# A change to a kernel

A Trainium2 kernel in raw Bass. Each change is traced through the code before it is run; then its result is given, and at the end why.

## The inputs

From the reference program:

~~~python
kernel_name = 'mk_seq_postln_d2_jaxref_r8_17c5dd'
~~~

The reference program's inputs, by name, type and shape:

~~~text
L0_attn_x: float32 [4, 512, 128]
L0_attn_Wq: float32 [128, 128]
L0_attn_bq: float32 [128]
L0_attn_Wk: float32 [128, 32]
L0_attn_bk: float32 [32]
L0_attn_Wv: float32 [128, 32]
L0_attn_bv: float32 [32]
L0_attn_ln_g: float32 [128]
L0_attn_ln_b: float32 [128]
L0_attn_Wo: float32 [128, 128]
L0_attn_bo: float32 [128]
L0_ffn_gate_w: float32 [8, 128]
L0_ffn_w1: float32 [8, 128, 704]
L0_ffn_w2: float32 [8, 704, 128]
L0_ffn_w3: float32 [8, 128, 704]
L1_attn_Wq: float32 [128, 64]
L1_attn_Wk: float32 [128, 64]
L1_attn_Wv: float32 [128, 128]
L1_ffn_W1: float32 [128, 512]
L1_ffn_b1: float32 [512]
L1_ffn_quantum_phases: float32 [512]
L1_ffn_quantum_weights_real: float32 [512]
L1_ffn_quantum_weights_imag: float32 [512]
L1_ffn_W2: float32 [512, 128]
L1_ffn_b2: float32 [128]
~~~

## The kernel

This version passes the check below. Parts that the changes do not touch are left out, as marked.

~~~python
from contextlib import ExitStack
import numpy as np
import concourse.bass as bass
from concourse import mybir
FP32 = mybir.dt.float32
FP32R = mybir.dt.float32r
BF16 = mybir.dt.bfloat16
I32 = mybir.dt.int32
ALU = mybir.AluOpType
ACT = mybir.ActivationFunctionType
AX = mybir.AxisListType
P = 128
B, S, D = 4, 512, 128
NT = S // P
H, G, HD = 4, 4, 8
NH = H * G
KV = H * HD
PARTS = 3
TERMS = PARTS * PARTS
ROWS = 96
E, FF0 = 4, 704
FULL = FF0 // P
TAIL = FF0 - FULL * P
NM = E * FF0 // P
DQ = 64
FF1 = 512
NF = FF1 // P
EPS = 1e-5
NEG = -1e30
SCALE0 = float(HD) ** -0.5
SCALE1 = float(DQ) ** -0.5
TWO_PI = 2.0 * np.pi
PI_C1 = 6.28125
PI_C2 = float(np.float32(TWO_PI - PI_C1))
TURN = float(np.nextafter(np.float32(TWO_PI), np.float32(0)))
ROUND = 1.5 * 2.0 ** 23
RSQRT_SEED = float(0x5F3759DF)
MAX_GROUPS = [(qt, h0, hn) for qt, hn in ((0, 4), (1, 2), (2, 1), (3, 1)) for h0 in range(0, NH, 2 * hn)]
UNITS = [[(0, h, 0, 0), (3, h, 512, 384), (1, h, 640, 128)] for h in range(H)]
UNITS.append([(2, h, 256 * h, 256) for h in range(H)])
NU = len(UNITS)
PLACE = {(kb, h): (u, col, q0) for u, unit in enumerate(UNITS) for kb, h, col, q0 in unit}
DOWN_BANKS = (5, 6, 7, 4)
# ... lines 44 to 49 left out
EXPERT_TILES = [[FULL * e + j for j in range(FULL)] + [E * FULL + e // 2] for e in range(E)]
W_TURNS = 10
N_FRONT = 35
N_BACK = 51
X1, S1, T1, V1, A1 = (6, 8, 10), (11, 12, 17), (14, 15, 19), (15, 16), (12, 13, 18)
FILL = (8, 3, 0, 0, 8)
SIN_AT = 3
TAIL_FILL = (16, 3, 3, 2, 4, 4, 14, 6, 8)
DOWN_PIECES = NT * E * 2
DOWN_EARLY = 21
LN_STAGES = 12
X3_EARLY = 3
OUT_AT = 14
N_VEC = 4 * NF + E + 4
def tiles_of(dst, src):
    pairs = [(dst[:, 0:E * FULL, :].rearrange("p (e n) c -> p e (n c)", e=E), src[:, :, 0:FULL * P])]
    for m in range(E // 2):
        pairs.append((dst[:, E * FULL + m, :].rearrange("p (e c) -> p e c", e=2),
                      src[:, 2 * m:2 * m + 2, FULL * P:FF0]))
    return pairs
class Chain:
    def __init__(self, eng, sem, per):
        self.eng, self.sem, self.per = eng, sem, per
    def begin(self, b):
        self.base, self.n = b * self.per, 0
    def mark(self, ins):
        self.n += 1
        ins.then_inc(self.sem, 1)
    def wait(self):
        self.eng.wait_ge(self.sem, self.base + self.n)
    def link(self, ins):
        self.mark(ins)
        self.wait()
    def end(self):
        assert self.n == self.per, (self.n, self.per)
def build(nc, x, Wq0, bq0, Wk0, bk0, Wv0, bv0, ln_g, ln_b, Wo0, bo0, gate_w, w1, w2, w3,
          Wq1, Wk1, Wv1, fW1, fb1, theta, w_real, w_imag, fW2, fb2, out):
    ctx = ExitStack()
    with ctx:
        def sb(name, shape, dt=FP32):
            return ctx.enter_context(nc.sbuf_tensor(name, shape, dt))
        def sem(name):
            return ctx.enter_context(nc.semaphore(name))
# ... lines 93 to 95 left out
        before = sb("before", [P, E, E])
# ... lines 97 to 122 left out
        zT = part_f
        qparts = sb("qparts", [P, PARTS, S], BF16)
        kparts = sb("kparts", [KV, PARTS, S], BF16)
        qstack = sb("qstack", [P, NH, S], BF16)
        kstack = sb("kstack", [P, H, S], BF16)
        vext = sb("vext", [P, NT, H, 32])
        negmax = sb("negmax", [P, NT, NH])
        mrow = sb("mrow", [NH, S])
        mparts = sb("mparts", [NH, PARTS, S], BF16)
        hidT = sb("hidT", [P, NM, S])
        flat = hidT[:].rearrange("p a b -> p (a b)")
        probs = flat[:, 0:2 * NU * 1024].rearrange("p (a u n) -> p a u n", a=2, u=NU)
        stage = flat[:, 0:2 * E * FF0].rearrange("p (w e n) -> p w e n", w=2, e=E)
        uT = sb("uT", [P, G, S])
        rden0 = sb("rden0", [P, NT, NH])
# ... lines 138 to 164 left out
        x3_hi, x3_lo = q1, k1a
        nmax1 = sb("nmax1", [P, 2, NT])
        den1 = sb("den1", [P, 2, NT])
        x3 = sb("x3", [P, NT, D])
        actT = uT
        y = sb("y", [P, NT, D])
        xT = y[:].rearrange("p t d -> p (t d)")
        carry = sb("carry", [P, 1 + G * NU])
        stats = [sb(f"stats{n}", [P, NT, 6]) for n in range(2)]
        mv = [sb(f"mv{n}", [P, NT, 2]) for n in range(2)]
        ln_s = [sb(f"ln_s{n}", [P, 4, NT]) for n in range(2)]
        ps = ctx.enter_context(nc.psum_tensor("ps", [P, 8, 512], FP32))
        q_scr = nc.dram_tensor("q_scr", (PARTS, HD, NH, S), BF16, kind="Internal").ap()
        k_scr = nc.dram_tensor("k_scr", (PARTS, HD, H, S), BF16, kind="Internal").ap()
        w_first = sem("w_first")
        w_in = sem("w_in")
        w_up_in = sem("w_up_in")
        w_down_in = sem("w_down_in")
        w_pool = sem("w_pool")
        w_zero = sem("w_zero")
        w_dve = sem("w_dve")
        w_act = sem("w_act")
        w_hi = sem("w_hi")
        w_lo = sem("w_lo")
        w_pe = sem("w_pe")
        x_in = sem("x_in")
        x_res = sem("x_res")
        qk_out = sem("qk_out")
        qk_in = sem("qk_in")
        m_in = sem("m_in")
        y_out = sem("y_out")
        pe_proj = sem("pe_proj")
        pe_max = sem("pe_max")
        pe_mrow = sem("pe_mrow")
        pe_unit = sem("pe_unit")
        pe_av = sem("pe_av")
        pe_o = sem("pe_o")
        pe_tail = sem("pe_tail")
        pe_up = sem("pe_up")
        act_xT = sem("act_xT")
        act_exp = sem("act_exp")
        act_zT = sem("act_zT")
        act_x1T = sem("act_x1T")
        act_gate = sem("act_gate")
        act_silu = sem("act_silu")
        pool_mask = sem("pool_mask")
        dve_part = sem("dve_part")
        act_part = sem("act_part")
        dve_qk = sem("dve_qk")
        dve_max = sem("dve_max")
        dve_mrow = sem("dve_mrow")
        dve_uT = sem("dve_uT")
        dve_o = sem("dve_o")
        dve_z = sem("dve_z")
        dve_wo = sem("dve_wo")
        dve_x1 = sem("dve_x1")
        dve_x1lo = sem("dve_x1lo")
        dve_lg = sem("dve_lg")
        dve_cw = sem("dve_cw")
        dve_hid = sem("dve_hid")
        ch0 = sem("ch0")
        pe_down = sem("pe_down")
        pe_x2 = sem("pe_x2")
        pe_s1 = sem("pe_s1")
        pe_pT = sem("pe_pT")
        pe_av1 = sem("pe_av1")
        pe_x3 = sem("pe_x3")
        pe_h1 = sem("pe_h1")
        pe_y = sem("pe_y")
        act_qk1 = sem("act_qk1")
        act_p1 = sem("act_p1")
        act_x3 = sem("act_x3")
        act_h1 = sem("act_h1")
        act_sin = sem("act_sin")
        act_relu = sem("act_relu")
        pool_x3 = sem("pool_x3")
        dve_y2 = sem("dve_y2")
        dve_x2 = sem("dve_x2")
        dve_x2T = sem("dve_x2T")
        dve_v1 = sem("dve_v1")
        dve_q1 = sem("dve_q1")
        dve_k1 = sem("dve_k1")
        dve_m1 = sem("dve_m1")
        dve_pT = sem("dve_pT")
        dve_r3 = sem("dve_r3")
        dve_x3 = sem("dve_x3")
        dve_x3lo = sem("dve_x3lo")
        dve_ang = sem("dve_ang")
        dve_act = sem("dve_act")
        dve_y = sem("dve_y")
        ch1 = sem("ch1")
        NG = len(MAX_GROUPS)
        NQ = G * NU
        block = ctx.enter_context(nc.Block())
        x_v = x.rearrange("b (t p) d -> b p t d", p=P)
        out_v = out.rearrange("b (t p) d -> b p t d", p=P)
        def row(ap, n):
            return ap.rearrange("(a n) -> a n", a=1).to_broadcast([P, n])
        N_FIRST, N_SMALL = 13, 10
        Z_DOWN, Z_CONST = 2, 8
        def final(b):
            return isinstance(b, int) and b == B - 1
        def bank1(b, n):
            return (5, 6, 0 if final(b) else 5)[n]
        def first(b):
            return isinstance(b, int) and b == 0
        @block.sync
        def _(sp):
            def load(dst, src, done=w_in):
                sp.dma_start(dst, src).then_inc(done, 16)
            def load_x(b):
                if not first(b):
                    sp.wait_ge(x_res, 1 * b)
                sp.dma_start(xin[:], x_v[bass.ds(b, 1)].rearrange("a p t d -> p (a t) d")).then_inc(x_in, 16)
            def restack(b):
                for n, (scr, parts) in enumerate(((q_scr, qparts), (k_scr, kparts))):
                    sp.wait_ge(dve_qk, 2 * b + 1 + n)
                    for a in range(PARTS):
                        sp.dma_start(scr[a].rearrange("d h n -> h d n"), parts[:, a, :]).then_inc(qk_out, 16)
                sp.wait_ge(qk_out, 16 * 2 * PARTS * (b + 1))
                for a in range(PARTS):
                    rows = slice(PARTS * HD * a, PARTS * HD * (a + 1))
                    sp.dma_start(qstack[rows], q_scr[a].rearrange("d h n -> d (h n)").unsqueeze(0)
                                 .to_broadcast([PARTS, HD, NH * S])).then_inc(qk_in, 16)
                sp.dma_start(kstack[0:TERMS * HD], k_scr.rearrange("c d h n -> (c d) (h n)").unsqueeze(0)
                             .to_broadcast([PARTS, PARTS * HD, H * S])).then_inc(qk_in, 16)
            def restack_max(b):
                sp.wait_ge(dve_mrow, 2 * b + 2)
                for a in range(PARTS):
                    sp.dma_start(qstack[ROWS + a:ROWS + a + 1], mparts[:, a, :]).then_inc(m_in, 16)
            def store(b):
                sp.wait_ge(dve_y, 1 * b + 1)
                sp.dma_start(out_v[bass.ds(b, 1)].rearrange("a p t d -> p (a t) d"), y[:]).then_inc(y_out, 16)
            load_x(0)
            sp.wait_ge(w_pool, 1)
            for n, v in enumerate((theta, w_real, w_imag, fb1)):
                load(vec_rows[NF * n:NF * (n + 1), :], v.rearrange("(f p) -> f p", p=P), w_first)
            load(vec_rows[4 * NF:4 * NF + E, :], gate_w[0:E, :], w_first)
            for n, v in enumerate((bq0, ln_g, ln_b, bk0)):
                k = 4 * NF + E + n
                load(vec_rows[k:k + 1, 0:v.shape[0]], v.rearrange("(a n) -> a n", a=1), w_first)
            load(wq0[:], Wq0, w_first)
            load(wk0[:], Wk0, w_first)
            load(wv0[:], Wv0, w_first)
            load(bv_r[:], row(bv0, KV), w_first)
            for w, src in enumerate((w1, w3)):
                sp.dma_start(stage[:, w], src[0:E].rearrange("e d n -> d e n")).then_inc(w_up_in, 16)
            load(bo_r[:], row(bo0, D))
            load(wo0[:], Wo0)
            load(f1[:], fW1)
            load(b2_r[:], row(fb2, D))
            load(wv1[:], Wv1)
            for half in range(2):
                load(wq1[:, half, :], Wq1)
                load(wk1[:, half, :], Wk1)
            load(f2[:], fW2.rearrange("(f p) d -> p f d", p=P))
            sp.wait_ge(w_zero, 2)
            restack(0)
            sp.wait_ge(w_pool, Z_DOWN)
            for e in range(E):
                n0 = e * (FULL + 1)
                sp.dma_start(down[:, n0:n0 + FULL, :],
                             w2[e, 0:FULL * P, :].rearrange("(j p) d -> p j d", p=P)).then_inc(w_down_in, 16)
                p0 = TAIL * (e % 2)
                sp.dma_start(down[p0:p0 + TAIL, n0 + FULL, :], w2[e, FULL * P:, :]).then_inc(w_down_in, 16)
            def element(b, more):
                if more:
                    load_x(b + 1)
                restack_max(b)
                if more:
                    restack(b + 1)
            element(0, True)
            with sp.Fori(1, B - 1) as b:
                element(b, True)
                store(b - 1)
            element(B - 1, False)
            store(B - 2)
            store(B - 1)
            sp.wait_ge(y_out, 16 * B + 1)
        @block.gpsimd
        def _(pool):
            gp = nc.gpsimd
            gp.memset(vec_rows[:], 0.0).then_inc(w_pool, 1)
            gp.memset(down[:, FULL::FULL + 1, :], 0.0).then_inc(w_pool, 1)
            pool.wait_ge(w_pool, 1)
            gp.memset(ident[:], 0.0)
            gp.memset(future_h[:], 0.0)
            gp.memset(before[:], 1.0)
            gp.memset(carry[:], 0.0)
            gp.memset(vext[:], 0.0).then_inc(w_pool, 1)
            pool.wait_ge(w_pool, 3)
            gp.affine_select(out=ident[:], in_=ident[:], compare_op=ALU.not_equal, fill=1.0, base=0,
                             pattern=[[-1, P]], channel_multiplier=1).then_inc(w_pool, 1)
            gp.affine_select(out=future_h[:], in_=future_h[:], compare_op=ALU.is_ge, fill=NEG, base=0,
                             pattern=[[0, 4], [-1, P]], channel_multiplier=1).then_inc(w_pool, 1)
            gp.affine_select(out=before[:], in_=before[:], compare_op=ALU.is_gt, fill=0.0, base=0,
                             pattern=[[1, E], [-1, E]], channel_multiplier=0).then_inc(w_pool, 1)
            gp.memset(vext[:, :, :, HD:HD + 1], 1.0).then_inc(w_pool, 1)
            pool.wait_ge(w_pool, 4)
            gp.tensor_copy(ident_h[:], ident[:]).then_inc(w_pool, 1)
            gp.memset(warm[:, 2:3], 0.0).then_inc(y_out, 1)
            def residual_x(b):
                if first(b):
                    pool.wait_ge(pe_proj, 1)
                else:
                    pool.wait_ge(dve_wo, 1 * b)
                gp.tensor_tensor(xres[:], xin[:], bo_r[:].unsqueeze(1).to_broadcast([P, NT, D]),
                                 ALU.add).then_inc(x_res, 1)
            def masks(b):
                for g in range(G):
                    for u in range(NU):
                        n = NU * g + u
                        pool.wait_ge(act_exp, NQ * b + n + 1)
                        gp.tensor_tensor(carry[:, n + 1:n + 2], carry[:, 0:1], carry[:, 0:1], ALU.add)
                        pr = probs[:, g % 2, u, :]
                        if u < H:
                            spots = [(pr[:, 0:P], [[1, P]]),
                                     (pr[:, 512:512 + 2 * P].rearrange("p (a q) -> p a q", a=2), [[0, 2], [1, P]])]
                        else:
                            spots = [(pr.rearrange("p (a q) -> p a q", a=H)[:, :, 0:P], [[0, H], [1, P]])]
                        for spot, pattern in spots:
                            last = gp.affine_select(out=spot, in_=spot, compare_op=ALU.is_ge, fill=0.0, base=0,
                                                    pattern=pattern, channel_multiplier=-1)
                        last.then_inc(pool_mask, 1)
            def residual_x3(b):
                pool.wait_ge(pe_x3, 1 * b + 1)
                gp.tensor_tensor(x3[:], x3[:], b2_r[:].unsqueeze(1).to_broadcast([P, NT, D]),
                                 ALU.add).then_inc(pool_x3, 1)
            pool.wait_ge(w_in, 16 * N_SMALL)
            residual_x(0)
            for n, (hi, lo) in enumerate(zip(up_hi, up_lo)):
                for k, (dst, src) in enumerate(tiles_of(lo, stage[:, n])):
                    pool.wait_ge(w_hi, 3 * n + k + 1)
                    gp.tensor_tensor(dst, src, tiles_of(hi, stage[:, n])[k][0].bitcast(FP32),
                                     ALU.subtract).then_inc(w_lo, 1)
            pool.wait_ge(w_hi, 7)
            gp.tensor_tensor(f1_lo[:], f1[:], f1_hi[:].bitcast(FP32), ALU.subtract).then_inc(w_lo, 1)
            masks(0)
            residual_x(1)
            with pool.Fori(1, B - 1) as b:
                masks(b)
                residual_x3(b - 1)
                residual_x(b + 1)
            masks(B - 1)
            residual_x3(B - 2)
            residual_x3(B - 1)
        @block.scalar
        def _(act):
            sc = nc.scalar
            def xT_out(b):
                act.wait_ge(pe_proj, 4 * b + 1)
                if not (isinstance(b, int) and b < 3):
                    act.wait_ge(y_out, 16 * (b - 2) + 1)
                sc.activation(xT, ps[:, 0, :], ACT.Copy).then_inc(act_xT, 1)
            def load_table(func, n):
                sc.activation(warm[:, n:n + 1], ident[:, 0:1], func)
            def part(b, which, a):
                dst, src, bias = ((qparts, ps[:, 1, :], bq_c), (kparts, ps[0:KV, 2, :], bk_c[0:KV]))[which]
                if a == 0:
                    act.wait_ge(pe_proj, 4 * b + 2 + which)
                    if which == 0 and not first(b):
                        act.wait_ge(qk_out, 16 * 2 * PARTS * b)
                    sc.activation(dst[:, a, :], src, ACT.Identity, bias=bias).then_inc(act_part, 1)
                else:
                    act.wait_ge(dve_part, 3 * b + 1 + which)
                    sc.activation(dst[:, a, :], rest[which], ACT.Copy).then_inc(act_part, 1)
            def exps(b, n):
                g, u = n // NU, n % NU
                act.wait_ge(pe_unit, NQ * b + n + 1)
                if n == 0 and first(b):
                    act.wait_ge(w_lo, 7)
                if g < 2:
                    if u == 0 and not first(b):
                        act.wait_ge(pe_down, NT * b)
                else:
                    act.wait_ge(pe_av, G * b + g - 1)
                pair = 2 * (n % 2)
                sc.activation(probs[:, g % 2, u, :].rearrange("p (a n) -> p a n", a=2),
                              ps[:, pair:pair + 2, :], ACT.Exp, scale=SCALE0).then_inc(act_exp, 1)
            def zT_out(b):
                act.wait_ge(pe_tail, 4 * b + 1)
                sc.activation(zT[:], ps[:, 7, :], ACT.Identity, bias=lnb_c,
                              scale=lng_c).then_inc(act_zT, 1)
            def x1_hi_out(b):
                act.wait_ge(pe_tail, 4 * b + 3)
                if not first(b):
                    act.wait_ge(pe_up, 2 * NM * b)
                sc.activation(x1_hi[:], ps[:, 7, :], ACT.Copy).then_inc(act_x1T, 1)
            def x1T_out(b):
                act.wait_ge(dve_x1lo, 1 * b + 1)
                sc.activation(x1T[:], ps[:, 7, :], ACT.Copy).then_inc(act_x1T, 1)
            def gate_tanh(b):
                act.wait_ge(dve_lg, 2 * b + 2)
                sc.activation(lgx[:, 3], lgx[:, 2], ACT.Tanh).then_inc(act_gate, 1)
            def silus(b, m):
                act.wait_ge(pe_up, 2 * NM * b + 2 * m + 1)
                if not (first(b) and m < 3):
                    act.wait_ge(dve_hid, NM * b + m - 2)
                sc.activation(silu[:, m % 3, :], ps[:, W1_BANKS[m], :], ACT.Silu).then_inc(act_silu, 1)
            def qk1_out(b):
                act.wait_ge(pe_x2, 4 * b + 2)
                sc.activation(q1[:], ps[:, 6, :], ACT.Copy).then_inc(act_qk1, 1)
                act.wait_ge(pe_x2, 4 * b + 3)
                sc.activation(k1a[:], ps[:, 5, :], ACT.Copy).then_inc(act_qk1, 1)
            def exp1(b, n):
                t0, nt = GROUPS1[n]
                act.wait_ge(dve_m1, NB1 * b + n + 1)
                if n == 2:
                    act.wait_ge(pe_pT, NB1 * b + 1)
                col = 0
                for t in range(t0, t0 + nt):
                    w = (t + 1) * P
                    last = sc.activation(prob1[n][:, col:col + w], ps[:, bank1(b, n), col:col + w], ACT.Exp,
                                         bias=nmax1[:, 1, t:t + 1], scale=SCALE1,
                                         accum_out=den1[:, 0, t:t + 1])
                    col += w
                last.then_inc(act_p1, 1)
            def x3_out(b):
                act.wait_ge(pe_x3, 1 * b + 1)
                sc.activation(x3_hi[:], ps[:, 6, :], ACT.Copy).then_inc(act_x3, 1)
            def hidden1_out(b, f):
                act.wait_ge(pe_h1, NF * b + f + 1)
                sc.activation(actT[:, f, :], ps[:, 5 + f % 2, :], ACT.Identity, bias=fb1_c[:, f:f + 1])
                sc.activation(ang[:, f, :], ps[:, 5 + f % 2, :], ACT.Identity, bias=th[:, 0, f:f + 1],
                              scale=0.1 / TWO_PI).then_inc(act_h1, 1)
            def sines(b, f):
                act.wait_ge(dve_ang, NF * b + f + 1)
                sc.activation(ang[:, f, :], ang[:, f, :], ACT.Sin, scale=TURN).then_inc(act_sin, 1)
            def rectify(b, f):
                act.wait_ge(dve_act, NF * b + f + 1)
                sc.activation(actT[:, f, :], actT[:, f, :], ACT.Relu).then_inc(act_relu, 1)
            xT_out(0)
            act.wait_ge(w_dve, 1)
            for a in range(2):
                for which in range(2):
                    part(0, which, a)
            act.wait_ge(w_dve, W_TURNS)
            sc.activation(th[:, 4:6, :], th[:, 2:4, :], ACT.Sin, scale=TURN).then_inc(w_act, 1)
            act.wait_ge(w_up_in, 32)
            for n, hi in enumerate(up_hi):
                for dst, src in tiles_of(hi, stage[:, n]):
                    sc.activation(dst, src, ACT.Copy).then_inc(w_hi, 1)
            act.wait_ge(w_in, 16 * N_SMALL)
            sc.activation(f1_hi[:], f1[:], ACT.Copy).then_inc(w_hi, 1)
            load_table(ACT.Exp, 1)
            def element(b, more, back):
                prev = b - 1
                for n in range(NQ):
                    exps(b, n)
                    if back and n == X1[1]:
                        qk1_out(prev)
                    for k in range(NB1):
                        if back and A1[k] == n:
                            exp1(prev, k)
                if more:
                    xT_out(b + 1)
                    part(b + 1, 0, 0)
                    part(b + 1, 1, 0)
                zT_out(b)
                load_table(ACT.Silu, 0)
                if back:
                    x3_out(prev)
                if back:
                    hidden1_out(prev, 0)
                    hidden1_out(prev, 1)
                x1_hi_out(b)
                if more:
                    part(b + 1, 0, 1)
                    part(b + 1, 1, 1)
                x1T_out(b)
                if back:
                    hidden1_out(prev, 2)
                    hidden1_out(prev, 3)
                for m in range(NM):
                    if more and m in (1, 2):
                        act.wait_ge(dve_qk, 2 * b + 2 + m)
                    silus(b, m)
                    if back and m == SIN_AT:
                        for f in range(NF):
                            sines(prev, f)
                    if back and 6 <= m < 10:
                        rectify(prev, m - 6)
                    if m == 6:
                        gate_tanh(b)
                load_table(ACT.Exp, 1)
# ... lines 550 to 569 left out
        def _(pe):
            mm, tr = nc.tensor.matmul, nc.tensor.transpose
            def split3(dst, hi, lo, vhi, vlo):
                mm(dst, hi, vhi, start=True, stop=False)
                mm(dst, hi, vlo, start=False, stop=False)
                return mm(dst, lo, vhi, start=False, stop=True)
            def cols(t):
                return slice(t * P, (t + 1) * P)
            def project(b):
                pe.wait_ge(x_in, 16 * b + 16)
                for t in range(NT):
                    last = tr(ps[:, 0, cols(t)], xin[:, t, :], ident[:])
                last.then_inc(pe_proj, 1)
            def project_qk(b):
                pe.wait_ge(act_xT, 1 * b + 1)
                mm(ps[:, 1, :], wq0[:], xT, start=True, stop=True).then_inc(pe_proj, 1)
                mm(ps[0:KV, 2, :], wk0[:], xT, start=True, stop=True).then_inc(pe_proj, 1)
            def project_v(b):
                for t in range(NT):
                    last = mm(ps[:, 3, KV * t:KV * (t + 1)], xT[:, cols(t)], wv0[:], start=True, stop=True)
                last.then_inc(pe_proj, 1)
            def keep_clock(n, bank):
                for _ in range(n):
                    mm(ps[:, bank, 0:P], ident[:], ident[:], start=True, stop=True)
            def scores_for_max(b, j):
                qt, h0, hn = MAX_GROUPS[j]
                n, pair = (qt + 1) * P, 2 * (j % 2)
                if j == 0:
                    pe.wait_ge(qk_in, 16 * (PARTS + 1) * (b + 1))
                if j >= 2:
                    pe.wait_ge(dve_max, NG * b + j - 1)
                elif not first(b):
                    pe.wait_ge(dve_hid, NM * b - 1 + j)
                for k in range(2 * hn):
                    dst = ps[:, pair + k // hn, k % hn * n:(k % hn + 1) * n]
                    mm(dst, qstack[0:ROWS, h0 + k, cols(qt)], kstack[0:ROWS, (h0 + k) % H, 0:n],
                       start=True, stop=False)
                    last = mm(dst[:, qt * P:n], ident_h[:], future_h[:, 0, :], start=False, stop=True)
                last.then_inc(pe_max, 1)
            def transpose_max(b):
                pe.wait_ge(dve_max, NG * (b + 1))
                for t in range(NT):
                    last = tr(ps[0:NH, 0, cols(t)], negmax[:, t, :], ident[:])
                last.then_inc(pe_mrow, 1)
            def exact_unit(b, n):
                g, u = n // NU, n % NU
                pair = 2 * (n % 2)
                if n == 0:
                    pe.wait_ge(m_in, 16 * PARTS * (b + 1))
                if n >= 2:
                    pe.wait_ge(act_exp, NQ * b + n - 1)
                for kb, h, col, q0 in UNITS[u]:
                    n_q = S - q0
                    last = mm(ps[:, pair + col // 512, col % 512:col % 512 + n_q], kstack[:, h, cols(kb)],
                              qstack[:, H * g + h, q0:S], start=True, stop=True)
                last.then_inc(pe_unit, 1)
# ... lines 626 to 642 left out
            def transpose_o(b, t):
                if t == 0:
                    pe.wait_ge(dve_uT, G * (b + 1))
                if t >= 2:
                    pe.wait_ge(dve_o, NT * b + t - 1)
                for g in range(G):
                    last = tr(ps[:, (7, 4)[t % 2], cols(g)], uT[:, g, cols(t)], ident[:])
                last.then_inc(pe_o, 1)
            def transpose_z(b):
                pe.wait_ge(dve_z, 1 * b + 1)
                for t in range(NT):
                    last = tr(ps[:, 7, cols(t)], attn[:, t, :], ident[:])
                last.then_inc(pe_tail, 1)
            def project_out(b):
                pe.wait_ge(act_zT, 1 * b + 1)
                for t in range(NT):
                    last = mm(ps[:, 4, cols(t)], zT[:, cols(t)], wo0[:], start=True, stop=True)
                last.then_inc(pe_tail, 1)
            def transpose_x1(b):
                pe.wait_ge(dve_x1, 1 * b + 1)
                for t in range(NT):
                    last = tr(ps[:, 7, cols(t)], x1[:, t, :], ident[:])
                last.then_inc(pe_tail, 1)
            def gate(b):
                pe.wait_ge(act_x1T, 2 * b + 2)
                for t in range(NT):
                    last = mm(ps[:, 4, E * t:E * (t + 1)], x1T[:, cols(t)], gateT, start=True, stop=True)
                last.then_inc(pe_tail, 1)
# ... lines 671 to 689 left out
            def experts_down(b, n):
                t, e, half = n // (2 * E), n // 2 % E, n % 2
                if n == 0:
                    pe.wait_ge(dve_hid, NM * (b + 1))
                for j in ((0, 1, 2), (3, 4, 5))[half]:
                    last = mm(ps[:, DOWN_BANKS[t], cols(e)], hidT[:, EXPERT_TILES[e][j], cols(t)],
                              down[:, e * (FULL + 1) + j, :], start=(e == 0 and j == 0),
                              stop=(j == FULL), skip_group_check=True)
                if e == E - 1 and half:
                    last.then_inc(pe_down, 1)
# ... lines 700 to 731 left out
            def transpose_p1(b, n):
                t0, nt = GROUPS1[n]
                pe.wait_ge(act_p1, NB1 * b + n + 1)
                for k in range(sum(t + 1 for t in range(t0, t0 + nt))):
                    last = tr(ps[:, bank1(b, n), cols(k)], prob1[n][:, cols(k)], ident[:])
                last.then_inc(pe_pT, 1)
            def values1(b, n):
                t0, nt = GROUPS1[n]
                pe.wait_ge(dve_pT, NB1 * b + n + 1)
                k = 0
                for t in range(t0, t0 + nt):
                    for kb in range(t + 1):
                        last = mm(ps[:, bank1(b, n), cols(t - t0)], probT1[n][:, cols(k)], v1[:, kb, :],
                                  start=(kb == 0), stop=(kb == t))
                        k += 1
                last.then_inc(pe_av1, 1)
            def transpose_x3(b):
                pe.wait_ge(dve_x3, 1 * b + 1)
                for t in range(NT):
                    last = tr(ps[:, 6, cols(t)], x3[:, t, :], ident[:])
                last.then_inc(pe_x3, 1)
            def hidden1(b, f):
                if f == 0:
                    pe.wait_ge(dve_x3lo, 1 * b + 1)
                if f >= 2:
                    pe.wait_ge(act_h1, NF * b + f - 1)
                split3(ps[:, 5 + f % 2, :], f1_hi[:, cols(f)], f1_lo[:, cols(f)],
                       x3_hi[:], x3_lo[:]).then_inc(pe_h1, 1)
            def output1(b, f):
                if f == 0:
                    pe.wait_ge(act_h1, NF * b + 3)
                pe.wait_ge(act_relu, NF * b + f + 1)
                for t in range(NT):
                    last = mm(ps[:, 5, cols(t)], actT[:, f, cols(t)], f2[:, f, :], start=(f == 0 and t == 0),
                              stop=(f == NF - 1), skip_group_check=True)
                if f == NF - 1:
                    last.then_inc(pe_y, 1)
            pe.wait_ge(w_pool, Z_CONST)
            pe.wait_ge(w_first, 16 * N_FIRST)
            tr(ps[:, 5, 0:N_VEC], vec_rows[:], ident[0:N_VEC, 0:N_VEC]).then_inc(w_pe, 1)
# ... lines 772 to 775 left out
            def element(b, more, back):
                prev = b - 1
                for j in range(NG):
                    scores_for_max(b, j)
                    if back and j < DOWN_EARLY:
                        experts_down(prev, j)
                    elif not back:
                        keep_clock(2, 7)
                transpose_max(b)
                if back:
                    for n in range(DOWN_EARLY, DOWN_PIECES):
                        experts_down(prev, n)
                for n in range(NQ):
                    exact_unit(b, n)
                    for step, at in ((project1, X1), (scores1, S1), (transpose_p1, T1), (values1, V1)):
                        for k in range(len(at)):
                            if back and at[k] == n:
                                step(prev, k)
                    if n > NU and 1 <= n % NU <= 3:
                        values(b, n // NU - 1, n % NU - 1)
                values(b, G - 1, 0)
                if back:
                    values1(prev, NB1 - 1)
                values(b, G - 1, 1)
                values(b, G - 1, 2)
                for t in range(NT):
                    transpose_o(b, t)
                if more:
                    project(b + 1)
                    project_qk(b + 1)
                keep_clock(FILL[0], 0)
                transpose_z(b)
                keep_clock(FILL[1], 0)
                project_out(b)
                if back:
                    transpose_x3(prev)
                if more:
                    project_v(b + 1)
                if back:
                    for f in range(3):
                        hidden1(prev, f)
                keep_clock(FILL[2 if back else 4], 0)
                transpose_x1(b)
                if back:
                    hidden1(prev, 3)
                keep_clock(FILL[3], 0)
                if first(b):
                    pe.wait_ge(w_lo, 7)
                for m in range(NM):
                    experts_up(b, m, more, back)
                    if m == 1:
                        gate(b)
                    if back and 9 <= m < 13:
                        output1(prev, m - 9)
                if first(b):
                    pe.wait_ge(w_down_in, 16 * 2 * E)
# ... lines 832 to 838 left out
            for k in range(3):
                project1(B - 1, k)
                keep_clock(TAIL_FILL[1 + k], 1)
            for n, step in enumerate((scores1, transpose_p1, values1)):
                for k in range(NB1):
                    step(B - 1, k)
# ... lines 845 to 853 left out
        def _(dve):
# ... lines 855 to 857 left out
            def per_tile(ap):
                return ap.unsqueeze(2).to_broadcast([P, NT, D])
            def layer_norm(chain, n, src, dst, done, stages=range(LN_STAGES), tiles=range(NT)):
                var, root, r, g = (ln_s[n][:, i, :] for i in range(4))
                for k in stages:
                    if k > 0:
                        chain.wait()
                    if k == 0:
                        for t in tiles:
                            last = ve.bn_stats(stats[n][:, t, :], src[:, t, :])
                        chain.mark(last)
                    elif k == 1:
# ... lines 870 to 888 left out
                    else:
                        for t in range(NT):
                            last = ve.tensor_scalar(dst[:, t, :], src[:, t, :], mv[n][:, t, 0:1],
                                                    root[:, t:t + 1], ALU.subtract, ALU.mult)
                        last.then_inc(done, 1)
            def part_rest(b, which, a):
                dst, src, bias = ((qparts, ps[:, 1, :], bq_c), (kparts, ps[0:KV, 2, :], bk_c[0:KV]))[which]
                work = rest[which]
                dve.wait_ge(act_part, 4 * b + 2 * a - 1 + which)
                if a == 1:
                    ve.scalar_tensor_tensor(work, src, bias, dst[:, 0, :], ALU.add,
                                            ALU.subtract).then_inc(dve_part, 1)
                else:
                    ve.tensor_tensor(dst[:, 2, :], work, dst[:, 1, :], ALU.subtract).then_inc(dve_qk, 1)
            def values_in(b):
                dve.wait_ge(pe_proj, 4 * b + 4)
                if not first(b):
                    dve.wait_ge(pe_av, G * b)
                ve.tensor_tensor(vext[:, :, :, 0:HD],
                                 ps[:, 3, 0:NT * KV].rearrange("p (t h d) -> p t h d", t=NT, h=H),
                                 bv_r[:].rearrange("p (a h d) -> p a h d", a=1, h=H).to_broadcast([P, NT, H, HD]),
                                 ALU.add).then_inc(dve_part, 1)
            def maxima(b, j):
                qt, h0, hn = MAX_GROUPS[j]
                n = (qt + 1) * P
                dve.wait_ge(pe_max, NG * b + j + 1)
                if j == 0 and not first(b):
                    dve.wait_ge(pe_mrow, 1 * b)
                pair = 2 * (j % 2)
                ve.tensor_reduce(negmax[:, qt, h0:h0 + 2 * hn].rearrange("p (a h) -> p a h", a=2),
                                 ps[:, pair:pair + 2, 0:hn * n].rearrange("p a (h n) -> p a h n", h=hn),
                                 axis=AX.X, op=ALU.max, negate=True).then_inc(dve_max, 1)
            def max_parts(b):
                dve.wait_ge(pe_mrow, 1 * b + 1)
                if not first(b):
                    dve.wait_ge(m_in, 16 * PARTS * b)
                front.link(ve.tensor_copy(mparts[:, 0, :], ps[0:NH, 0, :]))
                ve.tensor_tensor(mrow[:], ps[0:NH, 0, :], mparts[:, 0, :], ALU.subtract).then_inc(dve_mrow, 1)
                dve.wait_ge(dve_mrow, 2 * b + 1)
                front.link(ve.tensor_copy(mparts[:, 1, :], mrow[:]))
                ve.tensor_tensor(mparts[:, 2, :], mrow[:], mparts[:, 1, :], ALU.subtract).then_inc(dve_mrow, 1)
            def uT_out(b, g):
                dve.wait_ge(pe_av, G * b + g + 1)
                ve.tensor_copy(uT[:, g, :], ps[:, (7, 4)[g % 2], :]).then_inc(dve_uT, 1)
# ... lines 933 to 945 left out
            def norm_z(b, k):
                if k == 0:
                    dve.wait_ge(dve_o, NT * (b + 1))
                    if not first(b):
                        dve.wait_ge(pe_tail, 4 * b)
                layer_norm(front, 0, att, attn, dve_z, (k,), (NT - 1,))
            def norm_x1(b, k):
                if k == 0:
                    dve.wait_ge(pe_tail, 4 * b + 2)
                    dve.wait_ge(x_res, 1 * b + 1)
                    ve.tensor_tensor(res1[:].rearrange("p t d -> p (t d)"), ps[:, 4, :],
                                     xres[:].rearrange("p t d -> p (t d)"), ALU.add).then_inc(dve_wo, 1)
                    dve.wait_ge(dve_wo, 1 * b + 1)
                    if not first(b):
                        dve.wait_ge(dve_y2, 2 * b)
                layer_norm(front, 0, res1, x1, dve_x1, (k,))
            def x1_lower(b):
                dve.wait_ge(act_x1T, 2 * b + 1)
                ve.tensor_tensor(x1_lo[:], ps[:, 7, :], x1_hi[:].bitcast(FP32), ALU.subtract).then_inc(dve_x1lo, 1)
# ... lines 965 to 989 left out
                elif k == 7:
                    front.mark(ve.tensor_reduce(lgs[:], lgx[:, 1], axis=AX.X, op=ALU.add))
                elif k == 8:
                    ve.tensor_tensor(lgx[:, 2], lg[:], lgs[:].unsqueeze(2).to_broadcast([P, NT, E]),
                                     ALU.subtract).then_inc(dve_lg, 1)
            def gate_weights(b):
                dve.wait_ge(act_gate, 1 * b + 1)
                ve.scalar_tensor_tensor(cw[:], lgx[:, 3], 1.0, lgx[:, 0], ALU.add, ALU.mult).then_inc(dve_cw, 1)
            def expert_hidden(b, m):
                dve.wait_ge(act_silu, NM * b + m + 1)
                dve.wait_ge(pe_up, 2 * NM * b + 2 * m + 2)
                if m == 0:
                    dve.wait_ge(pe_av, G * (b + 1))
                ve.tensor_tensor(hidT[:, m, :], silu[:, m % 3, :], ps[:, W3_BANKS[m], :],
                                 ALU.mult).then_inc(dve_hid, 1)
            def mix(b, tiles):
                if 0 in tiles:
                    back.begin(b)
                    dve.wait_ge(dve_cw, 1 * b + 1)
                for e in range(E):
                    for t in tiles:
                        if e == 0:
                            dve.wait_ge(pe_down, NT * b + t + 1)
                        src = x1 if e == 0 else res
                        ins = ve.scalar_tensor_tensor(res[:, t, :], ps[:, DOWN_BANKS[t], e * D:(e + 1) * D],
                                                      cw[:, t, e:e + 1], src[:, t, :], ALU.mult, ALU.add)
                    if e < E - 1:
                        back.link(ins)
                ins.then_inc(dve_y2, 1)
            def norm_x2(b):
                mix(b, range(NT - 1))
                dve.wait_ge(dve_y2, 2 * b + 1)
                for t in range(NT - 1):
                    ve.bn_stats(stats[1][:, t, :], res[:, t, :])
                mix(b, (NT - 1,))
                dve.wait_ge(dve_y2, 2 * (b + 1))
                layer_norm(back, 1, res, x2, dve_x2, tiles=(NT - 1,))
            def x2T_out(b):
                dve.wait_ge(pe_x2, 4 * b + 1)
                ve.tensor_copy(x2T[:], ps[:, 5, :]).then_inc(dve_x2T, 1)
            def v1_out(b):
                dve.wait_ge(pe_x2, 4 * b + 4)
                ve.tensor_copy(four[:, 1, :], ps[:, 6, :]).then_inc(dve_v1, 1)
            def qk_halves1(b):
                dve.wait_ge(act_qk1, 2 * b + 1)
                ve.tensor_tensor(q1[64:P, :], ps[64:P, 6, :], q1[64:P, :].bitcast(FP32),
                                 ALU.subtract).then_inc(dve_q1, 1)
                dve.wait_ge(act_qk1, 2 * b + 2)
                ve.tensor_copy(k1b[64:P, :], ps[64:P, 5, :])
                back.link(ve.tensor_tensor(k1b[0:64, :], ps[0:64, 5, :], k1a[0:64, :].bitcast(FP32),
                                           ALU.subtract))
                ve.tensor_tensor(k1a[64:P, :], ps[64:P, 5, :], k1a[64:P, :].bitcast(FP32),
                                 ALU.subtract).then_inc(dve_k1, 1)
            def maximum1(b, n):
                t0, nt = GROUPS1[n]
                dve.wait_ge(pe_s1, NB1 * b + n + 1)
                col = 0
                for t in range(t0, t0 + nt):
                    w = (t + 1) * P
                    last = ve.tensor_reduce(nmax1[:, 0, t:t + 1], ps[:, bank1(b, n), col:col + w], axis=AX.X,
                                            op=ALU.max, negate=True)
                    col += w
                back.link(last)
                ve.tensor_scalar(nmax1[:, 1, t0:t0 + nt], nmax1[:, 0, t0:t0 + nt], SCALE1, None,
                                 ALU.mult).then_inc(dve_m1, 1)
            def probs_out1(b, n):
                t0, nt = GROUPS1[n]
                dve.wait_ge(pe_pT, NB1 * b + n + 1)
                if n == 2:
                    dve.wait_ge(pe_av1, NB1 * b + 1)
                w = P * sum(t + 1 for t in range(t0, t0 + nt))
                ve.tensor_copy(probT1[n][:, 0:w], ps[:, bank1(b, n), 0:w]).then_inc(dve_pT, 1)
            def attend1(b, n):
                t0, nt = GROUPS1[n]
                dve.wait_ge(act_p1, NB1 * b + n + 1)
                back.link(ve.reciprocal(den1[:, 1, t0:t0 + nt], den1[:, 0, t0:t0 + nt]))
                dve.wait_ge(pe_av1, NB1 * b + n + 1)
                for t in range(t0, t0 + nt):
                    last = ve.scalar_tensor_tensor(res[:, t, :], ps[:, bank1(b, n), (t - t0) * D:(t - t0 + 1) * D],
                                                   den1[:, 1, t:t + 1], x2[:, t, :], ALU.mult, ALU.add)
                last.then_inc(dve_r3, 1)
            def norm_x3(b, k):
                if k == 0:
                    dve.wait_ge(dve_r3, NB1 * (b + 1))
                layer_norm(back, 1, res, x3, dve_x3, (k,))
            def x3_lower(b):
                dve.wait_ge(act_x3, 1 * b + 1)
                ve.tensor_tensor(x3_lo[:], ps[:, 6, :], x3_hi[:].bitcast(FP32), ALU.subtract).then_inc(dve_x3lo, 1)
            def angle(b, f, k):
                a = ang[:, f, :]
                if k == 0:
                    dve.wait_ge(act_h1, NF * b + f + 1)
                    if f:
                        dve.wait_ge(dve_ang, NF * b + f)
                    back.mark(ve.tensor_scalar(ang_n[:], a, ROUND, ROUND, ALU.add, ALU.subtract))
                else:
                    back.wait()
                    ve.tensor_tensor(a, a, ang_n[:], ALU.subtract).then_inc(dve_ang, 1)
            def activate(b, f):
                dve.wait_ge(act_sin, NF * b + f + 1)
                ve.scalar_tensor_tensor(actT[:, f, :], ang[:, f, :], th[:, 1, f:f + 1],
                                        actT[:, f, :], ALU.mult, ALU.add).then_inc(dve_act, 1)
            def norm_out(b, k):
                if k == 0:
                    dve.wait_ge(pe_y, 1 * b + 1)
                    dve.wait_ge(pool_x3, 1 * b + 1)
                    back.link(ve.tensor_tensor(res[:].rearrange("p t d -> p (t d)"), ps[:, 5, :],
                                               x3[:].rearrange("p t d -> p (t d)"), ALU.add))
                    dve.wait_ge(y_out, 16 * b + 1)
                layer_norm(back, 1, res, y, dve_y, (k,))
                if k == LN_STAGES - 1:
                    back.end()
            def prepare():
                k = [1]
                def step(ins):
                    k[0] += 1
                    ins.then_inc(w_dve, 1)
                    dve.wait_ge(w_dve, k[0])
                step(ve.tensor_scalar(th[:, 6, :], theta_c, 1.0 / TWO_PI, None, ALU.mult))
                step(ve.tensor_scalar(th[:, 6, :], th[:, 6, :], ROUND, ROUND, ALU.add, ALU.subtract))
                step(ve.scalar_tensor_tensor(th[:, 7, :], th[:, 6, :], -PI_C1, theta_c, ALU.mult, ALU.add))
                step(ve.scalar_tensor_tensor(th[:, 7, :], th[:, 6, :], -PI_C2, th[:, 7, :], ALU.mult, ALU.add))
                step(ve.tensor_scalar(th[:, 7, :], th[:, 7, :], 1.0 / TWO_PI, 0.5, ALU.mult, ALU.min))
                step(ve.tensor_scalar(th[:, 2, :], th[:, 7, :], -0.5, None, ALU.max))
                step(ve.tensor_scalar(th[:, 7, :], th[:, 2, :], 0.25, None, ALU.add))
                step(ve.tensor_scalar(th[:, 6, :], th[:, 7, :], ROUND, ROUND, ALU.add, ALU.subtract))
                step(ve.tensor_tensor(th[:, 3, :], th[:, 7, :], th[:, 6, :], ALU.subtract))
                assert k[0] == W_TURNS
                dve.wait_ge(w_act, 1)
                step(ve.tensor_tensor(th[:, 6, :], th[:, 5, :], w_real_c, ALU.mult))
                step(ve.tensor_tensor(th[:, 7, :], th[:, 4, :], w_imag_c, ALU.mult))
                step(ve.tensor_tensor(th[:, 6, :], th[:, 6, :], th[:, 7, :], ALU.add))
                step(ve.scalar_tensor_tensor(th[:, 0, :], fb1_c, 0.1 / TWO_PI, th[:, 2, :], ALU.mult, ALU.add))
                step(ve.scalar_tensor_tensor(th[:, 1, :], th[:, 6, :], 0.1, w_imag_c, ALU.mult, ALU.mult))
            ve.memset(qstack[64:P].rearrange("p h n -> p (h n)").bitcast(FP32), 0.0)
            ve.memset(kstack[64:P].rearrange("p h n -> p (h n)").bitcast(FP32), 0.0).then_inc(w_zero, 1)
            dve.wait_ge(w_first, 16 * N_FIRST)
            dve.wait_ge(w_pe, 1)
            ve.tensor_copy(vecs[:], ps[:, 5, 0:N_VEC]).then_inc(w_dve, 1)
            dve.wait_ge(w_dve, 1)
            part_rest(0, 0, 1)
            part_rest(0, 1, 1)
            part_rest(0, 0, 2)
            values_in(0)
            part_rest(0, 1, 2)
            dve.wait_ge(w_zero, 1)
            ve.memset(kstack[ROWS:ROWS + PARTS], 1.0).then_inc(w_zero, 1)
            prepare()
            def element(b, more, has_back):
                prev = b - 1
                front.begin(b)
                for j in range(NG):
                    maxima(b, j)
                max_parts(b)
                if has_back:
                    norm_x2(prev)
                    x2T_out(prev)
                    qk_halves1(prev)
                uT_out(b, 0)
                if has_back:
                    v1_out(prev)
                    maximum1(prev, 0)
                    maximum1(prev, 1)
                    probs_out1(prev, 0)
                    probs_out1(prev, 1)
                uT_out(b, 1)
                if has_back:
                    attend1(prev, 0)
                    attend1(prev, 1)
                    maximum1(prev, 2)
                    probs_out1(prev, 2)
                uT_out(b, 2)
                if has_back:
                    attend1(prev, 2)
                    norm_x3(prev, 0)
                uT_out(b, 3)
                if has_back:
                    for k in range(1, X3_EARLY):
                        norm_x3(prev, k)
                for t in range(NT):
                    divide(b, t)
                for k in range(LN_STAGES):
                    norm_z(b, k)
                if has_back:
                    for k in range(X3_EARLY, LN_STAGES):
                        norm_x3(prev, k)
                for k in range(LN_STAGES):
                    norm_x1(b, k)
                    if has_back and k == 0:
                        x3_lower(prev)
                if more:
                    part_rest(b + 1, 0, 1)
                    part_rest(b + 1, 1, 1)
                x1_lower(b)
                if more:
                    values_in(b + 1)
                    part_rest(b + 1, 0, 2)
                    part_rest(b + 1, 1, 2)
                if has_back:
                    for f in (0, 1):
                        angle(prev, f, 0)
                        angle(prev, f, 1)
                for m in range(NM):
                    expert_hidden(b, m)
                    if m == 0:
                        gate_choice(b, 0)
                    if has_back and m < 2:
                        angle(prev, m + 2, 0)
                        angle(prev, m + 2, 1)
                    if has_back and 3 <= m < 7:
                        activate(prev, m - 3)
                    if 2 <= m < 6:
                        for k in (2 * m - 3, 2 * m - 2):
                            gate_choice(b, k)
                    if m == 7:
                        gate_weights(b)
                        front.end()
                    if has_back and OUT_AT <= m < OUT_AT + LN_STAGES // 2:
                        norm_out(prev, 2 * (m - OUT_AT))
                        norm_out(prev, 2 * (m - OUT_AT) + 1)
            element(0, True, False)
            with dve.Fori(1, B - 1) as b:
                element(b, True, True)
            element(B - 1, False, True)
            last_b = B - 1
            norm_x2(last_b)
            x2T_out(last_b)
            qk_halves1(last_b)
            v1_out(last_b)
            for step in (maximum1, probs_out1, attend1):
                for n in range(NB1):
                    step(last_b, n)
            for k in range(LN_STAGES):
                norm_x3(last_b, k)
            x3_lower(last_b)
            for f in range(NF):
                for k in range(2):
                    angle(last_b, f, k)
                if f >= 2:
                    activate(last_b, f - 2)
            activate(last_b, 2)
            activate(last_b, 3)
            for k in range(LN_STAGES):
                norm_out(last_b, k)
_INS = ['L0_attn_x', 'L0_attn_Wq', 'L0_attn_bq', 'L0_attn_Wk', 'L0_attn_bk', 'L0_attn_Wv', 'L0_attn_bv',
        'L0_attn_ln_g', 'L0_attn_ln_b', 'L0_attn_Wo', 'L0_attn_bo', 'L0_ffn_gate_w', 'L0_ffn_w1', 'L0_ffn_w2',
        'L0_ffn_w3', 'L1_attn_Wq', 'L1_attn_Wk', 'L1_attn_Wv', 'L1_ffn_W1', 'L1_ffn_b1',
        'L1_ffn_quantum_phases', 'L1_ffn_quantum_weights_real', 'L1_ffn_quantum_weights_imag', 'L1_ffn_W2',
        'L1_ffn_b2']
def kernel(**inputs):
    import concourse.bacc as _bacc
    from concourse.bass_utils import run_bass_kernel_spmd as _run
    nc = _bacc.Bacc("TRN2", target_bir_lowering=False, num_devices=1)
    arrays, args = {}, []
    for name in _INS:
        a = np.ascontiguousarray(inputs[name])
        arrays[f"in_{name}"] = a
        args.append(nc.dram_tensor(f"in_{name}", a.shape, mybir.dt.from_np(a.dtype), kind="ExternalInput").ap())
    args.append(nc.dram_tensor("out_0", (B, S, D), FP32, kind="ExternalOutput").ap())
    build(nc, *args)
    r = _run(nc, [arrays], core_ids=[0])
    return r.results[0]["out_0"]
~~~

## The check

Each version is built for the chip and then run in the instruction-level simulator with its race detector on. The run must end, and the outputs must be finite and agree with the reference within bounds. A version can fail by a data race, a semaphore race, a deadlock, NaN or inf, wrong values, a read of memory that it has not written, or a refusal by the build. The simulator fills memory that was never written with NaN and refuses most reads of bytes that still belong to an earlier tile. The race detector takes semaphore waits and drains, with what follows from them, as order. Queue order serves between TensorE's matmuls and transposes, except in the row-tile case below; on another engine it does not order a compute instruction's write after an earlier compute instruction's read, whatever the distance. It also counts as data races, when nothing orders them, two engines on one PSUM bank and 32-partition quadrant, reads included; two matmuls from different row tiles of one tiling mode into one bank and quadrant; and two Pool instructions in which different Q7 cores both read or both write the same 16 partitions, the cores being counted from each operand's start partition. A wait on an engine's compute instruction covers its earlier compute instructions. Most reads of SBUF or PSUM bytes last written under another tensor's name are refused, padding included.

## Change 1, to the kernel above

~~~diff
--- before.py
+++ after.py
@@ -307,8 +307,6 @@
             load(wk0[:], Wk0, w_first)
             load(wv0[:], Wv0, w_first)
             load(bv_r[:], row(bv0, KV), w_first)
-            for w, src in enumerate((w1, w3)):
-                sp.dma_start(stage[:, w], src[0:E].rearrange("e d n -> d e n")).then_inc(w_up_in, 16)
             load(bo_r[:], row(bo0, D))
             load(wo0[:], Wo0)
             load(f1[:], fW1)
@@ -320,6 +318,8 @@
             load(f2[:], fW2.rearrange("(f p) d -> p f d", p=P))
             sp.wait_ge(w_zero, 2)
             restack(0)
+            for w, src in enumerate((w1, w3)):
+                sp.dma_start(stage[:, w], src[0:E].rearrange("e d n -> d e n")).then_inc(w_up_in, 16)
             sp.wait_ge(w_pool, Z_DOWN)
             for e in range(E):
                 n0 = e * (FULL + 1)
@@ -390,6 +390,8 @@
                 pool.wait_ge(pe_x3, 1 * b + 1)
                 gp.tensor_tensor(x3[:], x3[:], b2_r[:].unsqueeze(1).to_broadcast([P, NT, D]),
                                  ALU.add).then_inc(pool_x3, 1)
+            pool.wait_ge(w_zero, 1)
+            gp.memset(kstack[ROWS:ROWS + PARTS], 1.0).then_inc(w_zero, 1)
             pool.wait_ge(w_in, 16 * N_SMALL)
             residual_x(0)
             for n, (hi, lo) in enumerate(zip(up_hi, up_lo)):
@@ -1132,8 +1134,6 @@
             part_rest(0, 0, 2)
             values_in(0)
             part_rest(0, 1, 2)
-            dve.wait_ge(w_zero, 1)
-            ve.memset(kstack[ROWS:ROWS + PARTS], 1.0).then_inc(w_zero, 1)
             prepare()
             def element(b, more, has_back):
                 prev = b - 1
~~~

### Trace

1. Hunks in order.
- Hunk 1 removes the two `stage[:, w]` DMAs (`w_up_in`, +16 each) from SP's early loads.
- Hunk 2 puts them after `restack(0)`, before `sp.wait_ge(w_pool, Z_DOWN)`. It touches `stage` (a view of `hidT`, shared with `probs`) and `w_up_in`.
- Hunk 3 adds on Pool `pool.wait_ge(w_zero, 1)` and `gp.memset(kstack[ROWS:ROWS + PARTS], 1.0).then_inc(w_zero, 1)`: partitions 96 to 98, bf16.
- Hunk 4 removes that wait and memset from the Vector stream.

2. Does the later `stage` load close a cycle? `restack(0)` waits `dve_qk` ≥ 1, then ≥ 2, then `qk_out` ≥ 96. `dve_qk` comes from `part_rest(0, 0, 2)` and `part_rest(0, 1, 2)`, which need `act_part` ≥ 3 and ≥ 4. Scalar makes those four increments in `part(0, which, a)`, all before `act.wait_ge(w_up_in, 32)`. Nothing feeding `dve_qk` needs `w_up_in`, `w_hi` or `w_lo`. The printed Scalar and Vector lines hold no cycle. TensorE's prologue is partly left out and unchanged.

3. Is `stage` still ordered? Scalar reads it behind `w_up_in` ≥ 32, the full count of both DMAs. Pool reads it behind `w_hi` ≥ `3 * n + k + 1`, which follows the same wait. The first `probs` write, `exps(0, 0)`, waits `w_lo` ≥ 7, which covers Pool's six subtractions. `hidT` has no earlier writer. The DMAs only arrive later.

4. `w_zero` counts. Vector's `kstack[64:P]` memset gives 1. Pool waits for 1, and its memset gives 2. `sp.wait_ge(w_zero, 2)` needs both. The second increment is behind a wait on the first, so value 1 has one possible source. Pool's wait precedes its `w_in` wait, and Vector's memsets are its first instructions, so it is met early.

5. The `kstack` bytes. The zero memset of partitions 64 to 127 precedes Pool's write through `w_zero` ≥ 1. The `restack` DMA writes `kstack[0:72]` behind `w_zero` ≥ 2, disjoint from 96 to 98 and after the zeroing of 64 to 71. TensorE reads `kstack[:, h, ...]` in `exact_unit` after `qk_in` ≥ 64, which follows SP's `w_zero` wait. The removed Vector wait guarded only the memset that left with it. The operand is SBUF, starts at 96, and is written under its own name, so it is legal for Pool.

6. Pool neighbours of the new memset. The check counts as a race two Pool instructions in which different Q7 cores both write the same 16 partitions, counting cores from each operand's start partition. The new operand starts at 96 with 3 partitions, so core 0 writes the group 96 to 111. In a full 128-partition write, core 6 writes that group. The Trainium skill, GPSIMD Engine Reference, states that consecutive Pool instructions form no barrier between cores; by the check's rule, a semaphore wait or an explicit drain has to order such a pair.

7. Earlier full-width Pool writes. Increments of `w_pool`: `vec_rows` 1, `down` 2, `vext` 3, `ident` select 4, `future_h` select 5, `before` select 6, `vext` ones 7, `ident_h` copy 8, matching `Z_CONST = 8`. Pool's last own wait is `pool.wait_ge(w_pool, 4)`, covering up to the `ident` select. The `future_h` and `before` selects, the `vext[..., HD:HD + 1]` memset and the `ident_h` copy are not covered. `before` is `[P, E, E]` and `vext` is `[P, NT, H, 32]`, so both are written on partitions 96 to 111 by core 6.

8. Does `w_zero` ≥ 1 bring that order? Its increment comes from Vector's second instruction, which has no wait before it. It carries nothing about Pool's writes. Before the change, the memset ran on Vector, and every printed Pool operand with a shape in view started at partition 0, apart from none. Now core 0 writes group 96 to 111 of `kstack` unordered against core 6 writing that group of `before` and `vext`. This holds on every schedule.

9. Later neighbour. `residual_x(0)` writes `xres` on all partitions behind `w_in` ≥ 160 and `pe_proj` ≥ 1. Neither follows `w_zero` ≥ 2: the `w_in` loads are issued before SP's `w_zero` wait. That is a second unordered pair of the same kind.

10. Does the rule need the same bytes? As worded it names the same 16 partitions only, and byte overlap would be caught by the ordinary rule anyway. The tensors differ, which leaves some doubt. The Trainium skill does not say how the detector treats this.

11. Weighing. The moved DMAs, `w_zero` counts and `kstack` values close by steps 2 to 5. The remaining fault is the Pool memset at partition 96, unordered against the full-width writes before it and `residual_x(0)` after it. It is met in the prologue. The forecast is a data race between Q7 cores.

Verdict before the run: it fails with a data race (chance of passing: 17 in 100).

### Result

The version failed with a data race.

~~~text
RaceCondition: Serialization hazard (Pool instruction with Q7 core 6 writing SBUF partitions 96-111 then Pool instruction with Q7 core 0 writing SBUF partitions 96-111): the earlier instruction is Pool instruction #18 and engine Pool is only synchronized with Pool instructions through #13 when the current instruction issues; two Q7 cores both reading, or both writing, the same 16 SBUF partitions at the same time can corrupt data and hang the Pool engine (seen on trn2 hardware). Make the Pool engine wait for the earlier instruction's completion before it issues the current one.
Earlier instruction:
I-205 :  PL Memset out=[dt.float32@warm_set+2:[[3, 128], [1, 1]]] mode=Const constant=0  update:S[y_out]++1
Current instruction:
I-207 :  PL Memset wait:S[w_zero]>=1 out=[dt.bfloat16@kstack_set+196608:[[2048, 3], [1, 2048]]] mode=Const constant=16256  update:S[w_zero]++1
~~~

## Trying a fix

Steps 6 to 9 found it. Instruction #18 is the `warm[:, 2:3]` memset (core 6, `y_out`); the current one is the `kstack` memset (core 0). A repair needs `y_out` ≥ 1 before that memset, covering all earlier Pool work, and `w_zero` ≥ 2 before `residual_x(0)`.

~~~diff
--- before.py
+++ after.py
@@ -391,6 +391,8 @@
                 gp.tensor_tensor(x3[:], x3[:], b2_r[:].unsqueeze(1).to_broadcast([P, NT, D]),
                                  ALU.add).then_inc(pool_x3, 1)
+            pool.wait_ge(y_out, 1)
             pool.wait_ge(w_zero, 1)
             gp.memset(kstack[ROWS:ROWS + PARTS], 1.0).then_inc(w_zero, 1)
+            pool.wait_ge(w_zero, 2)
             pool.wait_ge(w_in, 16 * N_SMALL)
             residual_x(0)
~~~

The `warm` memset is the last Pool instruction before the `kstack` one, so its count covers them all; the second wait closes the pair with `residual_x(0)`. Both counts come from Pool and from Vector's unwaited memset, so no cycle arises. The store DMAs raise `y_out` only after Pool has passed its wait. The remaining risk is a fault of the moved `stage` loads that the first one hid, such as a left-out TensorE prologue line; that looks small. Chance of passing: 91 in 100.

The patched version passed the check.

The pass confirms that `pool.wait_ge(y_out, 1)` before the `kstack` memset and `pool.wait_ge(w_zero, 2)` after it are enough for the check; the patched version was not run on a chip. This cures the fault and keeps both moves. It gives up the overlap of this memset with its Pool neighbours. Neither wait was tested alone, so the need for the second is not proven by a run.

## Why change 1 failed

The rule is in the check: two Pool instructions in which different Q7 cores write the same 16 partitions need a completion wait or an explicit drain between them, even in different tensors. Before the change the `kstack` memset ran on Vector, and the printed Pool operands start at partition 0, so each group kept its core. The message adds that such an overlap can corrupt data and hang Pool on trn2.

The trace in hindsight. The forecast was right. Steps 6 to 8 decided it: a Pool write that starts at partition 96, with `w_zero` carrying no Pool order.

Step 7's list of uncovered writes omits the `warm` memset, the direct neighbour, so step 8 named `before` and `vext` instead. The rule it applied is the same.

The result settles step 10's doubt: `warm` and `kstack` share no bytes, yet the check objects.

Step 9's second pair was not run alone; the patched version closes it with `pool.wait_ge(w_zero, 2)`. Step 2 rested partly on left-out TensorE prologue lines, and the passing run shows no deadlock there.

To carry over. When an instruction moves onto Pool, count its Q7 cores from each operand's start partition. List the Pool accesses of the same kind, read with read or write with write, in which a different core touches the same 16 partitions, before and after it and in any tensor, and check that a completion wait or an explicit drain orders each pair. Accesses by the same core are not such a pair. A wait on another engine's increment orders a pair only if that increment itself follows the completion of the earlier Pool access.
